# A change to a kernel

A Trainium2 kernel in Tile for eight cores. Each change is traced through the code before it is run; then its result is given, and at the end why.

## The inputs

From the reference program:

~~~python
kernel_name = 'mk_adj_preln_d2_adj_128_8f1b4a'
~~~

The reference program's inputs, by name, type and shape, before any split over the cores:

~~~text
x: bfloat16 [16, 1024, 128]
adj: bfloat16 [1024, 1024]
L0_gnn_weight: bfloat16 [128, 128]
L0_gnn_bias: bfloat16 [128]
L1_gnn_w3_w: bfloat16 [128, 256]
L1_gnn_w3_b: bfloat16 [128]
L1_gnn_u3_w: bfloat16 [128, 128]
L1_gnn_u3_b: bfloat16 [128]
L1_gnn_w4_w: bfloat16 [128, 256]
L1_gnn_w4_b: bfloat16 [128]
L1_gnn_w5_w: bfloat16 [128, 256]
L1_gnn_w5_b: bfloat16 [128]
L1_gnn_u5_w: bfloat16 [128, 128]
L1_gnn_u5_b: bfloat16 [128]
~~~

## The kernel

This version passes the check below.

~~~python
from contextlib import ExitStack
from concourse import bass, mybir
from concourse.libnrt import ArmIdentity
from concourse.masks import make_identity
from concourse.kernels.custom_comms.operand import get_peer_info
BF = mybir.dt.bfloat16
F16 = mybir.dt.float16
F32 = mybir.dt.float32
ENG = mybir.EngineType
ACT = mybir.ActivationFunctionType
ALU = mybir.AluOpType
EPS = 1e-5
N, D, NB, NT, NH = 1024, 128, 2, 8, 2
HN = N // NH
STEPS = 5
CORES = 8
ARMS = 128
def input_shard_spec():
    return {"x": (("core_a", "core_b", "hbm"), None, None)}
def kernel(tc, ins, outs):
    nc = tc.nc
    x, adj, out = ins["x"][:, :, :], ins["adj"][:, :], outs[0][:, :, :]
    with ExitStack() as es:
        cst = es.enter_context(tc.tile_pool(name="cst", bufs=1))
        wk = es.enter_context(tc.tile_pool(name="wk", bufs=3))
        ps = es.enter_context(tc.tile_pool(name="ps", bufs=1, space=bass.MemoryType.PSUM))
        ident = cst.tile([128, 128], BF, name="ident")
        make_identity(nc, ident[:])
        identh = cst.tile([128, 128], F16, name="identh")
        nc.gpsimd.tensor_copy(identh[:], ident[:])
        eps = cst.tile([128, 1], F32, name="eps")
        warm = cst.tile([128, 1], F32, name="warm")
        nc.vector.memset(eps[:], EPS)
        nc.scalar.activation(out=warm[:], in_=eps[:], func=ACT.Sqrt)
        xs = [cst.tile([128, NT, D], BF, name=f"xs{b}") for b in range(NB)]
        adjn = [cst.tile([128, N], BF, name=f"adjn{t}") for t in range(NT)]
        adj_v = adj.rearrange("(p t) m -> p t m", t=NT)
        x_v = x.rearrange("b (p t) d -> b p t d", t=NT)
        w0 = cst.tile([128, D], BF, name="w0")
        w3 = cst.tile([128, 2 * D], BF, name="w3")
        w4 = cst.tile([128, 2 * D], BF, name="w4")
        w5 = cst.tile([128, 2 * D], BF, name="w5")
        u3 = cst.tile([128, D], BF, name="u3")
        u5 = cst.tile([128, D], BF, name="u5")
        b0 = cst.tile([128, D], BF, name="b0")
        bias = cst.tile([128, 5], BF, name="bias")
        nc.sync.dma_start(out=xs[0][:, 0:4], in_=x_v[0, :, 0:4])
        nc.sync.dma_start(out=xs[0][:, 4:8], in_=x_v[0, :, 4:8])
        nc.sync.dma_start(out=xs[1][:], in_=x_v[1])
        for t in range(NT):
            nc.sync.dma_start(out=adjn[t][:], in_=adj_v[:, t, :])
        nc.scalar.dma_start(out=b0[:], in_=ins["L0_gnn_bias"][:].rearrange("(a d) -> a d", a=1).broadcast_to([128, D]))
        nc.scalar.dma_start(out=w0[:], in_=ins["L0_gnn_weight"][:, :])
        for t, n in ((w4, "L1_gnn_w4_w"), (w3, "L1_gnn_w3_w"), (w5, "L1_gnn_w5_w"),
                     (u3, "L1_gnn_u3_w"), (u5, "L1_gnn_u5_w")):
            nc.sync.dma_start(out=t[:], in_=ins[n][:, :])
        for i, n in enumerate(("w3_b", "w4_b", "w5_b", "u3_b", "u5_b")):
            nc.sync.dma_start(out=bias[:, i:i + 1], in_=ins["L1_gnn_" + n][:].rearrange("(d a) -> d a", a=1))
        adjT = [cst.tile([128, NT, HN], BF, name=f"adjT{hf}") for hf in range(NH)]
        h0 = [cst.tile([128, NT, D], F16, name=f"h0{b}") for b in range(NB)]
        xb = cst.tile([128, NT, NB, D], F32, name="xb")
        x1 = cst.tile([128, NT, NB, D], F32, name="x1")
        hN = [[[cst.tile([128, 4, D], F16, name=f"hN{i}{b}{hf}") for hf in range(NH)] for b in range(NB)] for i in range(2)]
        hT = [[cst.tile([128, HN], F16, name=f"hT{b}{hf}") for hf in range(NH)] for b in range(NB)]
        class LN:
            def __init__(self, n, src, dst):
                self.n, self.src, self.dst = n, src, dst
                self.st = wk.tile([128, n, 6], F32, name=f"st{n}")
                self.mv = wk.tile([128, n, 2], F32, name=f"mv{n}")
                self.sd = wk.tile([128, n], F32, name=f"sd{n}")
                self.rs = wk.tile([128, n], F32, name=f"rs{n}")
                self.nm = wk.tile([128, n], F32, name=f"nm{n}")
            def stats(self, it):
                for i in it:
                    nc.vector.bn_stats(out=self.st[:, i, :], in_=self.src(i))
                for i in it:
                    nc.vector.bn_aggr(out=self.mv[:, i, :], in_=self.st[:, i, :])
            def sqrt(self):
                nc.scalar.activation(out=self.sd[:], in_=self.mv[:, :, 1], func=ACT.Sqrt, bias=eps[:])
            def coef(self):
                nc.vector.reciprocal(self.rs[:], self.sd[:])
                nc.vector.scalar_tensor_tensor(out=self.nm[:], in0=self.mv[:, :, 0], scalar=-1.0, in1=self.rs[:],
                                               op0=ALU.mult, op1=ALU.mult)
            def norm_act(self, it):
                for i in it:
                    nc.scalar.activation(out=self.dst(i), in_=self.src(i), func=ACT.Relu, bias=self.nm[:, i:i + 1],
                                         scale=self.rs[:, i:i + 1])
            def norm_ts(self, eng, it):
                for i in it:
                    eng.tensor_scalar(self.dst(i), self.src(i), self.rs[:, i:i + 1], self.nm[:, i:i + 1], op0=ALU.mult, op1=ALU.add)
        tp, mp, gp, mt, ln2 = {}, {}, {}, {}, {}
        def adj_t(tn):
            v = adjn[tn][:].rearrange("p (q t) -> p t q", t=NT)
            tp[tn] = ps.tile([128, NT, 128], BF, name=f"tp{tn}", tag=f"T{tn % 2}")
            for j in range(NT):
                nc.tensor.transpose(tp[tn][:, j], v[:, j], ident[:])
        def aT(tn):
            return adjT[tn // 4][:, :, (tn % 4) * 128:(tn % 4 + 1) * 128]
        def mm(b, tn):
            if tn not in mp:
                mp[tn] = ps.tile([128, NB, 128], F32, name=f"mp{tn}", tag=("M0", "M1", "C0", "C1")[tn % 4])
            for k in range(NT):
                nc.tensor.matmul(mp[tn][:, b], lhsT=h0[b][:, k], rhs=aT(tn)[:, k], start=(k == 0), stop=(k == NT - 1))
        def mcopy(tn):
            mt[tn] = wk.tile([128, NB, 128], BF, name="mT0")
            nc.scalar.copy(mt[tn][:], mp[tn][:])
        def w0_mm(tn):
            gp[tn] = ps.tile([128, NB, D], F32, name=f"gp{tn}", tag=f"G{tn % 2}")
            for b in range(NB):
                nc.tensor.matmul(gp[tn][:, b], lhsT=mt[tn][:, b], rhs=w0[:], start=True, stop=True)
        def x1_add(tn):
            nc.vector.tensor_add(x1[:, tn], gp[tn][:], xb[:, tn])
            ln2[tn] = LN(NB, lambda b: x1[:, tn, b], lambda b: hN[0][b][tn // 4][:, tn % 4])
            ln2[tn].stats(range(NB))
        def xb_add(b, hf):
            nc.gpsimd.tensor_add(xb[:, hf * 4:hf * 4 + 4, b], xs[b][:, hf * 4:hf * 4 + 4],
                                 b0[:].rearrange("p (a d) -> p a d", a=1).broadcast_to([128, 4, D]))
        w3s = cst.tile([128, D], F32, name="w3s")
        w4s = cst.tile([128, D], F32, name="w4s")
        wb = cst.tile([128, 3, D], F16, name="wb")
        bz = cst.tile([128, 3], F32, name="bz")
        def weights_pool():
            nc.gpsimd.tensor_add(w3s[:], w3[:, 0:D], w3[:, D:2 * D])
            nc.gpsimd.tensor_add(w4s[:], w4[:, 0:D], w4[:, D:2 * D])
            nc.gpsimd.tensor_copy(wb[:, 0], w4s[:])
            nc.gpsimd.tensor_sub(wb[:, 1], w3s[:], w4s[:])
            nc.gpsimd.tensor_add(wb[:, 2], w5[:, 0:D], w5[:, D:2 * D])
            nc.gpsimd.tensor_add(bz[:, 0:1], bias[:, 0:1], bias[:, 3:4])
            nc.gpsimd.tensor_add(bz[:, 1:2], bias[:, 1:2], bias[:, 3:4])
            nc.gpsimd.tensor_add(bz[:, 2:3], bias[:, 2:3], bias[:, 4:5])
        with tc.manual_schedule(engines={ENG.PE, ENG.DVE, ENG.Activation, ENG.Pool}):
            wp = ps.tile([128, 128], F32, name="wp", tag="C1")
            for j in range(24):
                nc.tensor.matmul(wp[:], lhsT=ident[:], rhs=ident[:], start=True, stop=True)
            la = LN(NT, lambda i: xs[0][:, i], lambda i: h0[0][:, i])
            lb = LN(NT, lambda i: xs[1][:, i], lambda i: h0[1][:, i])
            la.stats(range(0, 4))
            la.stats(range(4, 8))
            adj_t(0)
            la.sqrt()
            lb.stats((0, 1))
            la.coef()
            la.norm_ts(nc.gpsimd, (6, 7))
            la.norm_ts(nc.vector, (3, 4, 5))
            la.norm_act((0, 1, 2))
            lb.stats((2, ))
            nc.vector.tensor_scalar_max(h0[0][:, 3:8], h0[0][:, 3:8], 0.0)
            adj_t(1)
            nc.scalar.copy(aT(0), tp[0][:])
            mm(0, 0)
            lb.stats(range(3, 8))
            xb_add(0, 0)
            xb_add(1, 0)
            lb.sqrt()
            nc.vector.tensor_copy(aT(1), tp[1][:])
            adj_t(2)
            mm(0, 1)
            lb.coef()
            lb.norm_ts(nc.gpsimd, (6, 7))
            lb.norm_ts(nc.vector, (3, 4, 5))
            lb.norm_act((0, 1, 2))
            adj_t(3)
            nc.vector.tensor_copy(aT(2), tp[2][:])
            nc.vector.tensor_scalar_max(h0[1][:, 3:8], h0[1][:, 3:8], 0.0)
            nc.scalar.copy(aT(3), tp[3][:])
            mm(0, 2)
            xb_add(0, 1)
            xb_add(1, 1)
            weights_pool()
            for i in range(NT + 1):
                if i < NT:
                    if i >= 4:
                        mm(0, i)
                    mm(1, i)
                    if i == 0:
                        mm(0, 3)
                if i < NT:
                    mcopy(i)
                if i < 4:
                    adj_t(i + 4)
                    if i == 1:
                        nc.scalar.copy(aT(i + 4), tp[i + 4][:])
                    else:
                        nc.vector.tensor_copy(aT(i + 4), tp[i + 4][:])
                if 2 <= i <= NT:
                    ln2[i - 2].sqrt()
                if i >= 3:
                    ln2[i - 3].norm_act(range(NB))
                if 1 <= i <= NT:
                    w0_mm(i - 1)
                    x1_add(i - 1)
                if i == NT:
                    ln2[i - 1].sqrt()
                if 2 <= i <= NT:
                    ln2[i - 2].coef()
                if i == NT:
                    ln2[i - 1].coef()
                    for j in (i - 2, i - 1):
                        ln2[j].norm_act((0, ))
                        ln2[j].norm_ts(nc.vector, (1, ))
                        nc.vector.tensor_scalar_max(ln2[j].dst(1), ln2[j].dst(1), 0.0)
                if i == 5:
                    ph = ps.tile([128, 3, 128], F16, name="wph", tag="T0")
                    pb = ps.tile([128, 2, 128], BF, name="wpb", tag="T1")
                    for j in range(3):
                        nc.tensor.transpose(ph[:, j], wb[:, j], identh[:])
                    for j, u in enumerate((u3, u5)):
                        nc.tensor.transpose(pb[:, j], u[:], ident[:])
                    wh = cst.tile([128, 3, 128], F16, name="wh")
                    ub = cst.tile([128, 2, 128], BF, name="ub")
                    nc.scalar.copy(wh[:], ph[:])
                    nc.scalar.copy(ub[:], pb[:])
        wT = {"w4": wh[:, 0], "wd": wh[:, 1], "w5": wh[:, 2], "u3": ub[:, 0], "u5": ub[:, 1]}
        for hf in range(NH):
            for b in range(NB):
                p = ps.tile([128, 4, 128], F16, name="T", tag=f"T{b}")
                for j in range(4):
                    nc.tensor.transpose(p[:, j], hN[0][b][hf][:, j], identh[:])
                nc.vector.tensor_copy(hT[b][hf][:], p[:].rearrange("p a b -> p (a b)"))
        def unit(s, b, hf, lo, w, tiles):
            sl = slice(lo, lo + w)
            nt = w // 128
            M, G, C = (t[:, sl] for t in tiles[:3])
            hn = hN[s % 2][b]
            for t in range(NT):
                nc.tensor.matmul(M, lhsT=hn[t // 4][:, t % 4, :], rhs=adjT[hf][:, t, sl], start=(t == 0), stop=(t == NT - 1))
            mT = wk.tile([128, w], BF, name=f"mT{w}")
            nc.vector.tensor_copy(mT[:], M)
            h = hT[b][hf][:, sl]
            nc.tensor.matmul(G, lhsT=wT["u3"], rhs=h, start=True, stop=False)
            nc.tensor.matmul(G, lhsT=wT["w4"], rhs=mT[:], start=False, stop=True)
            r = wk.tile([128, w], F16, name=f"r{w}")
            nc.scalar.activation(out=r[:], in_=G, func=ACT.Sigmoid, bias=bz[:, 1:2])
            rh = wk.tile([128, w], F16, name=f"rh{w}")
            nc.vector.tensor_mul(rh[:], r[:], h)
            nc.tensor.matmul(G, lhsT=wT["wd"], rhs=mT[:], start=False, stop=True, skip_group_check=True)
            z = wk.tile([128, w], F16, name=f"z{w}")
            nc.scalar.activation(out=z[:], in_=G, func=ACT.Sigmoid, bias=bz[:, 0:1])
            nc.tensor.matmul(C, lhsT=wT["w5"], rhs=mT[:], start=True, stop=False)
            nc.tensor.matmul(C, lhsT=wT["u5"], rhs=rh[:], start=False, stop=True)
            hv = wk.tile([128, w], F16, name=f"hv{w}")
            df = wk.tile([128, w], F16, name=f"df{w}")
            if s == STEPS - 1 and b == NB - 1:
                nc.vector.tensor_mul(df[:], z[:], h)
                nc.vector.tensor_sub(df[:], h, df[:])
                nc.scalar.activation(out=hv[:], in_=C, func=ACT.Tanh, bias=bz[:, 2:3])
                nc.vector.tensor_mul(hv[:], z[:], hv[:])
                for j in range(nt):
                    js = slice(j * 128, (j + 1) * 128)
                    o = tiles[3][:, lo + j * 128:lo + (j + 1) * 128]
                    nc.tensor.matmul(o, lhsT=df[:, js], rhs=identh[:], start=True, stop=False)
                    nc.tensor.matmul(o, lhsT=hv[:, js], rhs=identh[:], start=False, stop=True)
            else:
                nc.scalar.activation(out=hv[:], in_=C, func=ACT.Tanh, bias=bz[:, 2:3])
                nc.vector.tensor_sub(df[:], hv[:], h)
                nc.vector.tensor_mul(df[:], df[:], z[:])
                nc.vector.tensor_add(h, df[:], h)
                for j in range(nt):
                    nc.tensor.transpose(tiles[3][:, lo + j * 128:lo + (j + 1) * 128], h[:, j * 128:(j + 1) * 128], identh[:])
            hnew = tiles[3][:, sl].rearrange("p (t d) -> p t d", d=D)
            if s < STEPS - 1:
                nc.vector.tensor_copy(hN[(s + 1) % 2][b][hf][:, lo // 128:lo // 128 + nt], hnew)
            else:
                res = cst.tile([128, w], BF, name=f"res{b}{hf}{lo}")
                t0 = hf * 4 + lo // 128
                nc.vector.tensor_add(res[:].rearrange("p (t d) -> p t d", d=D), hnew, x1[:, t0:t0 + nt, b])
                pieces.append((b, hf * HN + lo, w, res))
        pieces = []
        for s in range(STEPS):
            for b in range(NB):
                for hf in range(NH):
                    last = s == STEPS - 1 and b == NB - 1
                    tags = "MGM" if s == 0 and b == 0 else "CGC" if s == 0 else "MGC"
                    tiles = [ps.tile([128, HN], F32, name=n, tag=f"{g}{hf}") for n, g in zip("MGC", tags)]
                    tiles.append(ps.tile([128, HN], F32 if last else F16, name="Tl" if last else "T", tag=f"T{hf}"))
                    for lo, w in (((0, 256), (256, 256)) if last and hf else ((0, HN), )):
                        unit(s, b, hf, lo, w, tiles)
        pa_of = {}
        for k in range(ARMS):
            a = ArmIdentity(k, n=ARMS)
            pa_of[a.logical] = a.pa
        every = [cst.tile([128, CORES, p[2]], BF, name=f"every{i}") for i, p in enumerate(pieces)]
        out_v = out.rearrange("(r b) (p t) d -> b p r (t d)", b=NB, t=NT)
        with tc.collective(replica_groups=[list(range(CORES))], sems=len(pieces), shared_outs=[e[:] for e in every]) as cc:
            for i, (b, lo, w, res) in enumerate(pieces):
                for arm in tc.SwitchCoreId([ENG.Pool, ENG.SP], n=ARMS):
                    rank = arm.logical % CORES
                    root = pa_of[arm.logical - rank]
                    if rank:
                        peer = get_peer_info(arm.pa, root)
                        cc.remote_dma(every[i][:, rank, :], res[:], remote_sem=cc.sems[i], pid=peer.peer_pid,
                                      routing_id=peer.peer_routing_id, dma_engine_mask=peer.peer_dma_mask)
                    else:
                        if i == 0:
                            cc.wait_entry_barrier(synchronizes=[])
                        total = sum(bin(get_peer_info(pa_of[arm.logical + k], root).peer_dma_mask).count("1")
                                    for k in range(1, CORES))
                        cc.wait_inc(cc.sems[i], total, acquire=[every[i][:]])
                        nc.sync.dma_start(out=out_v[b, :, 0, lo:lo + w], in_=res[:])
                        nc.sync.dma_start(out=out_v[b, :, 1:, lo:lo + w], in_=every[i][:, 1:, :])
~~~

## The check

Each version is built for the chip and then run in the instruction-level simulator with its race detector on. The run must end, and the outputs must be finite and agree with the reference within bounds. A version can fail by a data race, a semaphore race, a deadlock, NaN or inf, wrong values, a read of memory that it has not written, or a refusal by the build. The simulator fills memory that was never written with NaN and refuses most reads of bytes that still belong to an earlier tile. Tile gives a tile its slot at its first write; tiles of one tag take their slots in the order in which the code first writes them, while other ready work may be reordered; a deadlock over slots is found when the kernel is built. The race detector takes semaphore waits and drains, with what follows from them, as order. Queue order serves between TensorE's matmuls and transposes, except in the row-tile case below; on another engine it does not order a compute instruction's write after an earlier compute instruction's read, whatever the distance. It also counts as data races, when nothing orders them, two engines on one PSUM bank and 32-partition quadrant, reads included; two matmuls from different row tiles of one tiling mode into one bank and quadrant; and two Pool instructions in which different Q7 cores both read or both write the same 16 partitions, the cores being counted from each operand's start partition. A wait on an engine's compute instruction covers its earlier compute instructions. Most reads of SBUF or PSUM bytes last written under another tensor's name are refused, padding included.

## Change 1, to the kernel above

~~~diff
--- before.py
+++ after.py
@@ -91,7 +91,7 @@
         tp, mp, gp, mt, ln2 = {}, {}, {}, {}, {}
         def adj_t(tn):
             v = adjn[tn][:].rearrange("p (q t) -> p t q", t=NT)
-            tp[tn] = ps.tile([128, NT, 128], BF, name=f"tp{tn}", tag=f"T{tn % 2}")
+            tp[tn] = ps.tile([128, NT, 128], BF, name=f"tp{tn}", tag=("T0", "T1", "G0", "G1", "T0", "T1", "T0", "T1")[tn])
             for j in range(NT):
                 nc.tensor.transpose(tp[tn][:, j], v[:, j], ident[:])
         def aT(tn):
@@ -140,30 +140,33 @@
             la.sqrt()
             lb.stats((0, 1))
             la.coef()
-            la.norm_ts(nc.gpsimd, (6, 7))
-            la.norm_ts(nc.vector, (3, 4, 5))
+            la.norm_ts(nc.gpsimd, (5, 6, 7))
+            la.norm_ts(nc.vector, (3, 4))
             la.norm_act((0, 1, 2))
-            lb.stats((2, ))
+            lb.stats((2, 3))
+            adj_t(1)
+            adj_t(2)
+            adj_t(3)
             nc.vector.tensor_scalar_max(h0[0][:, 3:8], h0[0][:, 3:8], 0.0)
-            adj_t(1)
             nc.scalar.copy(aT(0), tp[0][:])
             mm(0, 0)
-            lb.stats(range(3, 8))
+            lb.stats(range(4, 8))
+            nc.scalar.copy(aT(1), tp[1][:])
+            adj_t(4)
+            mm(0, 1)
+            lb.sqrt()
+            nc.vector.tensor_copy(aT(2), tp[2][:])
             xb_add(0, 0)
-            xb_add(1, 0)
-            lb.sqrt()
-            nc.vector.tensor_copy(aT(1), tp[1][:])
-            adj_t(2)
-            mm(0, 1)
+            adj_t(5)
+            mm(0, 2)
             lb.coef()
             lb.norm_ts(nc.gpsimd, (6, 7))
             lb.norm_ts(nc.vector, (3, 4, 5))
             lb.norm_act((0, 1, 2))
-            adj_t(3)
-            nc.vector.tensor_copy(aT(2), tp[2][:])
+            nc.vector.tensor_copy(aT(3), tp[3][:])
+            mm(0, 3)
             nc.vector.tensor_scalar_max(h0[1][:, 3:8], h0[1][:, 3:8], 0.0)
-            nc.scalar.copy(aT(3), tp[3][:])
-            mm(0, 2)
+            xb_add(1, 0)
             xb_add(0, 1)
             xb_add(1, 1)
             weights_pool()
@@ -172,16 +175,17 @@
                     if i >= 4:
                         mm(0, i)
                     mm(1, i)
-                    if i == 0:
-                        mm(0, 3)
                 if i < NT:
                     mcopy(i)
-                if i < 4:
-                    adj_t(i + 4)
-                    if i == 1:
-                        nc.scalar.copy(aT(i + 4), tp[i + 4][:])
-                    else:
-                        nc.vector.tensor_copy(aT(i + 4), tp[i + 4][:])
+                if i == 0:
+                    nc.scalar.copy(aT(4), tp[4][:])
+                    nc.vector.tensor_copy(aT(5), tp[5][:])
+                    adj_t(6)
+                if i == 1:
+                    nc.vector.tensor_copy(aT(6), tp[6][:])
+                    adj_t(7)
+                if i == 2:
+                    nc.scalar.copy(aT(7), tp[7][:])
                 if 2 <= i <= NT:
                     ln2[i - 2].sqrt()
                 if i >= 3:
@@ -225,7 +229,10 @@
             for t in range(NT):
                 nc.tensor.matmul(M, lhsT=hn[t // 4][:, t % 4, :], rhs=adjT[hf][:, t, sl], start=(t == 0), stop=(t == NT - 1))
             mT = wk.tile([128, w], BF, name=f"mT{w}")
-            nc.vector.tensor_copy(mT[:], M)
+            if s == STEPS - 1:
+                nc.scalar.copy(mT[:], M)
+            else:
+                nc.vector.tensor_copy(mT[:], M)
             h = hT[b][hf][:, sl]
             nc.tensor.matmul(G, lhsT=wT["u3"], rhs=h, start=True, stop=False)
             nc.tensor.matmul(G, lhsT=wT["w4"], rhs=mT[:], start=False, stop=True)
@@ -273,7 +280,7 @@
                     tags = "MGM" if s == 0 and b == 0 else "CGC" if s == 0 else "MGC"
                     tiles = [ps.tile([128, HN], F32, name=n, tag=f"{g}{hf}") for n, g in zip("MGC", tags)]
                     tiles.append(ps.tile([128, HN], F32 if last else F16, name="Tl" if last else "T", tag=f"T{hf}"))
-                    for lo, w in (((0, 256), (256, 256)) if last and hf else ((0, HN), )):
+                    for lo, w in (((0, 256), (256, 256)) if s == STEPS - 1 else ((0, HN), )):
                         unit(s, b, hf, lo, w, tiles)
         pa_of = {}
         for k in range(ARMS):
~~~

### Trace

1. The hunks in order.
   - `adj_t`: the tags of `tp[0..7]` become T0, T1, G0, G1, T0, T1, T0, T1.
   - Prologue: `la` index 5 moves from DVE to Pool. `lb.stats` is split (0,1), (2,3), (4..7). `adj_t(1..5)`, the `aT` copies, `mm(0, 1..3)` and `xb_add` are reordered.
   - Loop: `mm(0,3)` leaves it, and the copies of `tp[4..7]` and `adj_t(6)`, `adj_t(7)` sit in i = 0, 1, 2.
   - `unit`: at s = 4 the `mT` copy goes to ScalarE.
   - Last loop: every unit at s = 4 is split into (0,256) and (256,256), which changes `pieces`, `res`, `every` and `sems`.

2. Tag order of the transposes. Is any slot wanted before its holder is read?
   - T0 goes tp0, tp4, tp6, `wph`. tp0 is read by `nc.scalar.copy(aT(0), tp[0][:])` before `adj_t(4)`. tp4 is read in i = 0 by `nc.scalar.copy(aT(4), ...)` before `adj_t(6)`. tp6 is read by DVE in i = 1.
   - T1 goes tp1, tp5, tp7, `wpb`. `aT(1)` is copied before `adj_t(5)`, `aT(5)` in i = 0 before `adj_t(7)` in i = 1, and `aT(7)` in i = 2, before i = 5.
   - G0 goes tp2, gp0; G1 goes tp3, gp1. tp2 and tp3 are copied in the prologue, while `w0_mm(0)` and `w0_mm(1)` come in i = 1 and i = 2.
   - Each tile is 8*128*2 = 2048 bytes, one bank. Every release precedes the next first write.

3. Do the manual queues form a cycle?
   - PE: adj 0, 1, 2, 3, mm(0,0), adj 4, mm(0,1), adj 5, mm(0,2), mm(0,3), mm(1,0).
   - ACT: la.sqrt, la.norm_act, copy aT0, copy aT1, lb.sqrt, lb.norm_act, mcopy(0), copy aT4.
   - DVE: la.stats, lb.stats(0,1), la.coef, la norm 3, 4, lb.stats(2,3), max, lb.stats(4..7), aT2, lb.coef, lb norm, aT3, max, aT5.
   - Pool: la 5, 6, 7, xb(0,0), lb 6, 7, xb(1,0), xb(0,1), xb(1,1), weights.
   - mm(0,0) needs the DVE max, which needs Pool's la 5, 6, 7, which need la.coef: all earlier in their queues. adj 4 needs only ACT's aT0.
   - lb.sqrt needs lb.stats(4..7), which wait on nothing from PE. aT2 needs adj 2, ahead of mm(0,0) on PE. lb.coef needs lb.sqrt, behind aT1, which needs adj 1.
   - mm(0,3) needs aT3, which follows lb.coef. mm(1,0) needs the second max.
   - Every edge points back in code order, so no cycle is found.

4. Middle and last trips.
   - i = 1: mm(1,1), mcopy(1), copy aT6, adj 7, `w0_mm(0)` reading `mt[0]`, then `x1_add(0)`, which needs `xb` written by xb(0,0) and xb(1,0), both earlier on Pool.
   - i = 4: `mm(0, 4)` needs aT4 (i = 0) and slot M0, freed by mcopy(0).
   - i = 7: aT7 was copied at i = 2, and C1 was freed by mcopy(3).
   - i = 8 issues no mm, mcopy or adj, and its LN lines are untouched. No read precedes its write.

5. Coverage of elements. `la` has ACT 0–2, DVE 3–4, Pool 5–7, and the max over 3:8 applies Relu to the last five. The stats of `lb` cover 0–7 once. Pool's `tensor_scalar` reads SBUF only, which is legal. The Pool operands all start at partition 0, so a Q7 core keeps its own 16 partitions.

6. Does moving `mm(0,3)` before `mm(1,*)` clear another accumulation? mp3 holds C1, taken earlier by `wp`, whose matmuls are done in PE order. `mm(1,3)` starts a second group in the same bank after `mm(0,3)` has ended. The Trainium skill's PSUM page says `first_mm` clears bits and not data, so the finished half keeps its sums.

7. Split units share banks. G at lo = 0 runs u3 (start), w4, sigmoid r, then wd with `start=False` onto bits that must still be set. Could u3 with `start=True` at lo = 256 slip in before wd, since these units lie outside `manual_schedule`?
   - Both halves are slices of one tile. Tile serializes different engines on one bank of a tensor.
   - u3(256) must follow the ACT read of z(0), and z(0) must follow wd(0), which produces its input. The bits therefore survive until wd(0) has added.

8. The other banks by the same test. M(256) follows the ScalarE copy of M(0), a different engine on the same bank. C(256) follows tanh(0), which needs both C matmuls. The T transposes at lo = 256 follow the DVE add reading `hnew` at lo = 0. No two engines meet unordered on one bank.

9. `nc.scalar.copy(mT[:], M)`: a PSUM fp32 source and a bf16 SBUF output are legal for ScalarE. The written bytes are the same `mT`, whose readers w4, wd and w5 follow by tracked dependency.

10. b = 0 at s = 4 takes the else branch with w = 256, so nt = 2.
    - `h` is a 256-column slice of `hT`, updated in place after its readers u3, rh and df. Transposes j = 0, 1 write lo+0 and lo+128 of the F16 T tile from F16 `h`.
    - `hn` is `hN[0]`, last written at s = 3 as `hN[(3 + 1) % 2]`. `t0 = hf * 4 + lo // 128` gives 0, 2, 4, 6, matching `x1[:, t0:t0 + 2, b]`.
    - The wk names with 256 already exist with bufs 3. A fourth first write waits for an older unit, which needs nothing newer.

11. Pieces. There were five (512, 512, 512, 256, 256); there are now eight of 256.
    - The names `res{b}{hf}{lo}` are distinct. `res` totals 2048*2 = 4096 bytes and `every` 8*2048*2 = 32768 bytes per partition, both unchanged.
    - Offsets hf*512+lo are 0, 256, 512, 768 for each b, so every output column is stored once.

12. Could the semaphores or the receives clash? `sems=len(pieces)` gives eight. Piece i uses `cc.sems[i]` alone, and `total` sums the mask bits of peers 1 to 7 for that piece. The rank slots of `every[i]` are disjoint, and the root's stores read `every[i]` after `wait_inc` with `acquire`. The entry barrier stays at i = 0. Eight is small beside the 256 hardware semaphores on the core, of which some are reserved; a builder limit on sems per collective is not printed.

13. Weighing. No fault is found. The riskiest new access is wd(0) against the second half's `start=True` in the same G bank, closed by the sigmoid `z` read of `G` standing between them. Next is the G0/G1 reuse for tp2 and tp3, closed by `nc.vector.tensor_copy(aT(2), tp[2][:])` and the `aT(3)` copy ahead of `w0_mm`. The forecast is a pass, with the larger count of collective pieces as the residual doubt.

Verdict before the run: it passes the check (chance of passing: 88 in 100).

### Result

The version passed the check.

## Why change 1 passed

A near version deadlocked:

~~~text
concourse.bass_interp.DeadlockException: Deadlock detected!
Tile gp0_416 (needed by I-417, InstMatmult from kernel.py::110) is waiting for a slot of tag 'G0' of pool 'ps' (bufs=1); all of that tag's slots are held by tp6_355.
If the tiles on a line above must be live at the same time, raise bufs= for their tag or give some of them another tag.
Core 0, ins I-418, InstMatmult from kernel.py::110 deadlocked waiting for instruction I-417, InstMatmult from kernel.py::110 to start in instruction I-418
Core 0, ins I-419, InstTensorTensor from kernel.py::112 deadlocked waiting for instruction I-418, InstMatmult from kernel.py::110 to complete in instruction I-419
[cut]
~~~

From that version to this one:

~~~diff
--- before.py
+++ after.py
@@ -92,5 +92,5 @@
         def adj_t(tn):
             v = adjn[tn][:].rearrange("p (q t) -> p t q", t=NT)
-            tp[tn] = ps.tile([128, NT, 128], BF, name=f"tp{tn}", tag=("T0", "T1", "G0", "G1")[tn % 4])
+            tp[tn] = ps.tile([128, NT, 128], BF, name=f"tp{tn}", tag=("T0", "T1", "G0", "G1", "T0", "T1", "T0", "T1")[tn])
             for j in range(NT):
                 nc.tensor.transpose(tp[tn][:, j], v[:, j], ident[:])
@@ -165,5 +165,4 @@
             lb.norm_act((0, 1, 2))
             nc.vector.tensor_copy(aT(3), tp[3][:])
-            adj_t(6)
             mm(0, 3)
             nc.vector.tensor_scalar_max(h0[1][:, 3:8], h0[1][:, 3:8], 0.0)
@@ -179,11 +178,13 @@
                 if i < NT:
                     mcopy(i)
-                if i < 4:
-                    if i == 0:
-                        adj_t(7)
-                    if i in (0, 2):
-                        nc.scalar.copy(aT(i + 4), tp[i + 4][:])
-                    else:
-                        nc.vector.tensor_copy(aT(i + 4), tp[i + 4][:])
+                if i == 0:
+                    nc.scalar.copy(aT(4), tp[4][:])
+                    nc.vector.tensor_copy(aT(5), tp[5][:])
+                    adj_t(6)
+                if i == 1:
+                    nc.vector.tensor_copy(aT(6), tp[6][:])
+                    adj_t(7)
+                if i == 2:
+                    nc.scalar.copy(aT(7), tp[7][:])
                 if 2 <= i <= NT:
                     ln2[i - 2].sqrt()
~~~

The easiest place to break is the reuse of the one-slot tags G0 and G1 by both transposes and `w0_mm`. In the passing version G0 goes from tp2 to gp0. The line `nc.vector.tensor_copy(aT(2), tp[2][:])` stands in the prologue, before `w0_mm(0)` at i = 1. The list `("T0", "T1", "G0", "G1", "T0", "T1", "T0", "T1")[tn]` sends tp6 and tp7 to T0 and T1, where tp4 and tp5 are copied in i = 0 and tp6 at i = 1.

The near version used `[tn % 4]` and issued `adj_t(6)` in the prologue, so tp6 held G0. Its copy was an ACT copy at i = 2, behind `mcopy(2)`. That copy needs `mm(1, 2)`, which stands on PE after `w0_mm(0)`, and `w0_mm(0)` needs G0. The message names this: gp0 waits for G0, "held by tp6_355". I-418 queues behind I-417, and I-419, the add in `x1_add` that reads gp0, waits for I-418 to complete. tp7 on G1 would likely have met gp1 in the same way (not run).

The deciding rule comes from the code and the message: under `manual_schedule`, with bufs=1, a tile's last read must not stand behind work that needs the next tile of its tag.

On a chip. No chip run of this version is shown, and a pass in the simulator leaves that open.

The trace in hindsight. The forecast was right. Steps 2 and 3 decided it: every T0, T1, G0 and G1 holder is read before the next first write, and no queue edge points forward.

Two small slips. Step 2, "Each tile is 8*128*2 = 2048 bytes", holds for the tp tiles only: gp is 1024 bytes, `wph` 768, `wpb` 512; each still takes one bank. Step 12, "the root's stores read `every[i]`": one of the two stores does, the other reads `res`. Neither touches the finding.

Step 12 rested in part on a builder limit that is not printed; the pass settles that eight pieces are accepted and that the split units are ordered and give right values in the simulator.

To carry over. When transposes borrow a one-slot PSUM tag from a later stage of a manually scheduled loop, list the tag's tiles in first-write order and check that each tile's last read stands, on its own engine's queue, ahead of anything that needs the next tile.
